# A change to a kernel

A Trainium2 kernel in Tile. Each change is traced through the code before it is run; then its result is given, and at the end why.

## The inputs

From the reference program:

~~~python
kernel_name = 'mk_seq_preln_d4_jaxref_r8_2dfd1f'
~~~

The reference program's inputs, by name, type and shape:

~~~text
L0_attn_x: float32 [4, 1024, 128]
L0_attn_Wq: float32 [128, 128]
L0_attn_Wk: float32 [128, 128]
L0_attn_Wv: float32 [128, 128]
L0_attn_Wb: float32 [128, 8]
L0_attn_ln_w: float32 [128]
L0_attn_ln_b: float32 [128]
L0_ffn_W1: float32 [128, 512]
L0_ffn_b1: float32 [512]
L0_ffn_quantum_phases: float32 [512]
L0_ffn_quantum_weights_real: float32 [512]
L0_ffn_quantum_weights_imag: float32 [512]
L0_ffn_W2: float32 [512, 128]
L0_ffn_b2: float32 [128]
L1_attn_W_Q: float32 [128, 128]
L1_attn_W_KV: float32 [128, 256]
L1_attn_W1: float32 [128, 128]
L1_attn_b1: float32 [128]
L1_attn_W2: float32 [128, 128]
L1_attn_b2: float32 [128]
L1_ffn_gate_w: float32 [128, 8]
L1_ffn_gate_b: float32 [8]
L1_ffn_expert_w: float32 [8, 128, 128]
L1_ffn_expert_b: float32 [8, 128]
L2_attn_Wq: float32 [128, 128]
L2_attn_bq: float32 [128]
L2_attn_Wk: float32 [128, 128]
L2_attn_bk: float32 [128]
L2_attn_Wv: float32 [128, 1024]
L2_attn_bv: float32 [1024]
L2_attn_gamma: float32 [128]
L2_attn_beta: float32 [128]
L2_ffn_W_r: float32 [128, 128]
L2_ffn_W_k: float32 [128, 128]
L2_ffn_W_v: float32 [128, 128]
L2_ffn_mu_r: float32 [128]
L2_ffn_mu_k: float32 [128]
L3_attn_q_w: float32 [128, 128]
L3_attn_k_w: float32 [128, 128]
L3_attn_v_w: float32 [128, 128]
L3_attn_out_w: float32 [128, 128]
L3_attn_out_b: float32 [128]
L3_ffn_w_gate: float32 [8, 128]
L3_ffn_w1: float32 [8, 128, 64]
L3_ffn_w2: float32 [8, 64, 128]
L3_ffn_w3: float32 [8, 128, 64]
L3_ffn_sw1: float32 [128, 128]
L3_ffn_sw2: float32 [128, 128]
L3_ffn_sw3: float32 [128, 128]
L3_ffn_expert_bias: float32 [8]
~~~

## The kernel

This version passes the check below. Parts that the changes do not touch are left out, as marked.

~~~python
import math
from contextlib import ExitStack
import concourse.bass as bass
import concourse.tile as tile
from concourse import mybir
from concourse._compat import with_exitstack
from concourse.masks import make_identity
F32 = mybir.dt.float32
AF = mybir.ActivationFunctionType
ALU = mybir.AluOpType
AX = mybir.AxisListType
PSUM = bass.MemoryType.PSUM
P = 128
NB, SEQ, D = 4, 1024, 128
TPB = SEQ // P
NT = NB * TPB
# ... lines 17 to 20 left out
class Net:
    def __init__(self, ctx, tc, w, out):
# ... lines 23 to 25 left out
        self.const = ctx.enter_context(tc.tile_pool(name="const", bufs=1))
# ... lines 27 to 30 left out
        self.ones = self.const.tile([P, P], F32, tag="ones", name="ones")
        nc.vector.memset(self.ones, 1.0)
# ... lines 33 to 36 left out
        self.ahead = {}
# ... lines 38 to 57 left out
    def tok(self, t, n=P):
# ... lines 59 to 72 left out
    def layernorm(self, twice=None):
        tc = self.tc
        with tc.tile_pool(name="ln", bufs=2) as pool, tc.tile_pool(name="ln_ps", bufs=4, space=PSUM) as ps:
# ... lines 76 to 81 left out
    def ln_moments(self, pool, b, twice=None):
        nc = self.nc
        if b not in self.ahead:
            self.ln_sums(pool, b)
        s, q = self.ahead.pop(b)
# ... lines 87 to 101 left out
    def ln_roots(self, pool, bs):
        nc = self.nc
        for b in bs:
            if b not in self.ahead:
                self.ln_sums(pool, b)
        for b in bs:
            del self.ahead[b]
# ... lines 109 to 114 left out
    def ln_sums(self, pool, b):
# ... lines 116 to 121 left out
        self.ahead[b] = s, q
# ... lines 123 to 141 left out
    def ln_scale(self, pool, ps, b, by, twice=None):
        nc = self.nc
        xn = pool.tile([P, TPB, D], F32, tag="xn", name="xn")
        self.ln_rows(xn, b, by)
        for n in range(TPB // 4):
            tp = ps.tile([P, 4, P], F32, tag="tp", name="tp")
            for i in range(4):
                nc.tensor.transpose(tp[:, i, :], xn[:, 4 * n + i, :], self.ident)
            dst = self.tok(b * TPB + 4 * n, 512)
            src_ = tp.rearrange("p a b -> p (a b)")
            if twice is not None:
                nc.scalar.activation(dst, src_, AF.Identity, bias=twice[1], scale=twice[0])
            else:
                nc.scalar.copy(dst, src_)
    def add_bias(self, t, bias):
        xs = self.x[:, t : t + 4, :]
        self.nc.gpsimd.tensor_add(xs, xs, bias.unsqueeze(1).to_broadcast([P, 4, D]))
    def add_four(self, t, ps):
        xs = self.x[:, t : t + 4, :]
        self.nc.vector.tensor_add(xs, ps, xs)
    def add_x(self, t, ps):
        self.nc.vector.tensor_add(self.x[:, t, :], ps, self.x[:, t, :])
    def l0_attn_load(self):
        nc = self.nc
        w = self.const.tile([P, 264], F32, tag="wkvb", name="wkvb")
        nc.sync.dma_start(w[:, 0:128], self.w["L0_attn_Wk"])
        nc.sync.dma_start(w[:, 128:256], self.w["L0_attn_Wv"])
        nc.sync.dma_start(w[:, 256:264], self.w["L0_attn_Wb"])
        self.l0 = (w, self.mat("L0_attn_Wq"), self.spread("L0_attn_ln_w"), self.spread("L0_attn_ln_b"))
    def l0_attn(self):
        nc, tc = self.nc, self.tc
        wkvb, wq, ln_w, ln_b = self.l0
        H, HD, C = 8, 16, 32
        NS, LAG = SEQ // C, 15
        PARTS = (1, 4, 8, 12, 16, 20, 24, 28, 31)
        mm = nc.tensor.matmul
        tok = self.xnT.rearrange("p (c r) -> p c r", r=P)
        with ExitStack() as c_:
            one = c_.enter_context(tc.tile_pool(name="dn1", bufs=1))
            two = c_.enter_context(tc.tile_pool(name="dn2", bufs=2))
            dram = c_.enter_context(tc.tile_pool(name="dnd", bufs=1, space=bass.MemoryType.DRAM))
            ld = dram.tile([NS, NB, H, C, C], F32, tag="ld", name="ld")
            td = dram.tile([NS, NB, H, C, C], F32, tag="td", name="td")
            od = dram.tile([NB, SEQ, D], F32, tag="od", name="od")
            def ring(n, shape, tag):
                ts = [one.tile(shape, F32, tag=f"{tag}{i}", name=f"{tag}{i}") for i in range(n)]
                for t in ts:
                    nc.gpsimd.memset(t, 0.0)
                return ts
            def band(a, mul, off, n, rep):
                for base, m in ((0, 1), (n - 1, -1)):
                    nc.gpsimd.affine_select(
                        out=a, in_=a, compare_op=ALU.is_ge, fill=0.0, base=base,
                        pattern=[[-m * n, mul]] + ([[0, rep]] if rep else []), channel_multiplier=m,
                    )
            vk = one.tile([P, NS, H, 2 * HD], F32, tag="vk", name="vk")
            beta = one.tile([P, NS, H], F32, tag="beta", name="beta")
            rn = one.tile([P, NS, H], F32, tag="rn", name="rn")
            kns = ring(LAG + 2, [P, H, C], "kn")
            tbs = ring(4, [P, H, P], "tb")
            wqp = self.padded(one, "wqp", wq, H, HD)
            ups = ring(2, [P, H, C], "uP")
            Ss = ring(2, [P, 2, NB, 64], "S")
            pick = one.tile([P, 4, HD], F32, tag="pick", name="pick")
            nc.vector.tensor_copy(pick, self.ident.rearrange("p (j v) -> p j v", j=4)[:, :, 0:HD])
            for S in Ss:
                nc.vector.tensor_scalar_mul(
                    S.rearrange("p g b (j v) -> p (g b) j v", j=4),
                    self.ident.rearrange("p (j v) -> p j v", j=4)[:, :, HD:].unsqueeze(1).to_broadcast([P, 2 * NB, 4, HD]),
                    -1.0,
                )
            bb = one.tile([P, NB], F32, tag="bb", name="bb")
            nc.gpsimd.memset(bb, 1.0)
            band(bb, NB, 0, C, 0)
            nbb = one.tile([P, NB], F32, tag="nbb", name="nbb")
            nc.gpsimd.tensor_scalar_mul(nbb, bb, -1.0)
            upper = one.tile([P, P], F32, tag="upper", name="upper")
            nc.gpsimd.memset(upper, 1.0)
            band(upper.rearrange("p (b i) -> p b i", b=NB), NB, 0, C, C)
            nc.gpsimd.affine_select(
                out=upper, in_=upper, compare_op=ALU.is_ge, fill=0.0, base=0,
# ... lines 223 to 229 stand in the diff
            )
            def heads(a):
                return a.rearrange("p (h d) -> p h d", h=H)
            def spread(a):
                return a.unsqueeze(2).to_broadcast([P, H, HD])
            with tc.tile_pool(name="dnl", bufs=NB) as ln, tc.tile_pool(name="dnp", bufs=3, space=PSUM) as pp_, tc.tile_pool(
                name="dnx", bufs=2, space=PSUM
            ) as ps:
                st = [self.stats(ln, self.x[:, b * TPB : (b + 1) * TPB, :], TPB) for b in range(NB)]
                for i in range(TPB):
                    c4 = slice(4 * i, 4 * i + 4)
                    tp = ps.tile([P, NB, P], F32, tag="tp", name="tp")
                    for b in range(NB):
                        xn = ln.tile([P, D], F32, tag="xn", name="xn")
                        self.norm(ln, xn, self.x[:, b * TPB + i, :], *st[b], i)
                        nc.tensor.transpose(tp[:, b, :], xn, self.ident)
                    nc.scalar.copy(
                        tok[:, c4].rearrange("p c (b t) -> p b c t", b=NB), tp.rearrange("p b (c t) -> p b c t", c=4)
                    )
                    for c in (4 * i, 4 * i + 2):
                        c2 = slice(c, c + 2)
                        pp = pp_.tile([P, 2, 512], F32, tag="pp", name="pp")
                        for j in range(2):
                            mm(pp[:, j, 0:264], lhsT=tok[:, c + j], rhs=wkvb, start=True, stop=True)
                        sg = two.tile([P, 2, 136], F32, tag="sg", name="sg")
                        nc.scalar.activation(sg, pp[:, :, 128:264], AF.Sigmoid)
                        v = two.tile([P, 256], F32, tag="pr", name="v", bufs=4).rearrange("p (c d) -> p c d", c=2)
                        nc.vector.tensor_mul(v, pp[:, :, 128:256], sg[:, :, 0:128])
                        nc.scalar.copy(vk[:, c2, :, 0:HD], pp[:, :, 0:128].rearrange("p c (h d) -> p c h d", h=H))
                        nc.vector.tensor_copy(beta[:, c2, :], sg[:, :, 128:136])
                        sh = [P, 2, H, HD]
                        nc.gpsimd.tensor_mul(
                            vk[:, c2, :, HD:], v.rearrange("p c (h d) -> p c h d", h=H),
                            sg[:, :, 128:136].unsqueeze(3).to_broadcast(sh),
                        )
                        sq = two.tile([P, 256], F32, tag="pr", name="sq", bufs=4).rearrange("p (c h d) -> p c h d", c=2, h=H)
                        nc.gpsimd.tensor_mul(sq, vk[:, c2, :, 0:HD], vk[:, c2, :, 0:HD])
                        nc.vector.tensor_reduce(rn[:, c2, :], sq, axis=AX.X, op=ALU.add)
                nc.scalar.activation(rn, rn, AF.Sqrt)
                for cs in (slice(0, 4), slice(4, NS)):
                    nc.vector.tensor_scalar_max(rn[:, cs, :], rn[:, cs, :], 1e-12)
                    nc.vector.reciprocal(rn[:, cs, :], rn[:, cs, :])
            psc = c_.enter_context(tc.tile_pool(name="dns", bufs=1, space=PSUM))
            ptp = c_.enter_context(tc.tile_pool(name="dnt", bufs=1, space=PSUM))
            psp = c_.enter_context(tc.tile_pool(name="dnu", bufs=1, space=PSUM))
            psm = c_.enter_context(tc.tile_pool(name="dnm", bufs=2, space=PSUM))
            c_.enter_context(tc.manual_schedule())
            sp = psp.tile([P, 2, NB, 64], F32, tag="sp", name="sp")
# ... lines 278 to 284 stand in the diff
                for g in range(2):
                    for j in range(4):
                        hr = slice(32 * j, 32 * j + 32)
                        mm(sc[:, j, g * P : g * P + P], lhsT=w[hr, g, :], rhs=r[hr, g, :], start=True, stop=True)
                return sc.rearrange("p j (g t) -> p j g t", g=2)
            def flip(c):
                kn = kns[c % len(kns)]
                nc.gpsimd.tensor_mul(kn[:, :, 0:HD], vk[:, c, :, 0:HD], spread(rn[:, c, :]))
                nc.gpsimd.tensor_mul(vk[:, c, :, 0:HD], kn[:, :, 0:HD], spread(beta[:, c, :]))
                tp = ptp.tile([P, 2, 2, P], F32, tag="tp", name="tp")
                for i, t in enumerate((kn, vk[:, c])):
                    for g in range(2):
                        nc.tensor.transpose(
                            tp[:, i, g, :], t[:, 4 * g : 4 * g + 4, :].rearrange("p a b -> p (a b)"), self.ident
                        )
                yield
                kt = two.tile([P, 2, P], F32, tag="kt", name="kt", bufs=LAG + 1)
                nc.scalar.copy(kt, tp[:, 0])
                bt = two.tile([P, 2, P], F32, tag="bt", name="bt", bufs=3)
                nc.scalar.copy(bt, tp[:, 1])
                kT[c] = (kt, bt)
            def gram(c):
                kt, bt = kT[c]
                sc = score(kt, bt, 0)
                yield
                kk = two.tile([P, H, P], F32, tag="kk", name="kk")
                nc.scalar.copy(kk.rearrange("p (j g) t -> p j g t", g=2), sc)
                for b in range(NB):
                    r = slice(C * b, C * b + C)
                    nc.sync.dma_start(ld[c, b].rearrange("h s t -> s h t"), kk[r, :, r])
                if c % 4 == 3:
# ... lines 316 to 338 stand in the diff
                    runs = [r for r in runs if next(r, self) is not self]
                    yield
            def fetch(c):
                tb = tbs[c % len(tbs)]
                for b in range(NB):
                    r = slice(C * b, C * b + C)
# ... lines 345 to 351 stand in the diff
                    rhs=tok[:, 4 * n : 4 * n + 4], start=True, stop=True,
                )
                nc.scalar.copy(qs[n][:, :, g, :], pq.rearrange("p (c t) -> p c t", c=4))
            def apply(c):
                tb = tbs[c % len(tbs)]
                wp = psm.tile([P, 2, P], F32, tag="sm", name="wp")
                for g in range(2):
                    for j in range(4):
                        mm(
                            wp[32 * j : 32 * j + 32, g, :], lhsT=vk[:, c, 4 * g + j, :], rhs=tb[:, 2 * j + g, :],
                            start=True, stop=True,
                        )
                return wp
            def with_state(out, w, g, start=True):
                for b in range(NB):
                    r = slice(C * b, C * b + C)
                    mm(out[r, g, :], lhsT=w[:, g, r], rhs=Ss[c % 2][:, g, b, :], start=start, stop=True, skip_group_check=not start)
            def attend(c):
                sc = score(kT[c][0], qs[c // 4][:, c % 4], 1)
                mt = two.tile([P, H, P], F32, tag="mt", name="mt")
                nc.vector.tensor_mul(
                    mt.rearrange("p (j g) t -> p j g t", g=2), sc,
                    upper.unsqueeze(1).unsqueeze(2).to_broadcast([P, 4, 2, P]),
                )
                del kT[c]
                return mt
            outs = {}
            def of(n):
                return self.x.rearrange("p (b t) d -> p t b d", b=NB)[:, n]
            def reload(n):
                o = two.tile([P, NB, D], F32, tag="on", name="on", bufs=3)
                nc.sync.dma_start(o, od[:, n * P : (n + 1) * P, :].rearrange("b p d -> p b d"))
                outs[n] = [o]
            def moments(n):
                o = outs[n][0]
                mv = two.tile([P, NB, 2], F32, tag="mv", name="mv", bufs=3)
                for b in range(NB):
                    st = two.tile([P, 6], F32, tag="st", name="st", bufs=4)
                    nc.vector.bn_stats(st, o[:, b, :])
                    nc.vector.bn_aggr(mv[:, b, :], st)
                outs[n].append(mv)
            def root(n):
                rs = two.tile([P, NB], F32, tag="rs", name="rs")
                nc.scalar.activation(rs, outs[n][1][:, :, 1], AF.Sqrt, bias=self.eps)
                outs[n].append(rs)
            def norm(n):
                o, mv, rs = outs.pop(n)
                nc.vector.reciprocal(rs, rs)
                for b in range(NB):
                    nc.vector.scalar_tensor_tensor(o[:, b, :], o[:, b, :], mv[:, b, 0:1], ln_w, ALU.subtract, ALU.mult)
                    xs = of(n)[:, b, :]
                    nc.vector.scalar_tensor_tensor(xs, o[:, b, :], rs[:, b : b + 1], xs, ALU.mult, ALU.add)
            def next_moments(n):
# ... lines 405 to 413 stand in the diff
                n, part = divmod(slot + 10, 4)
                cut = by_turns([solve(n - i, part + 4 * i) for i in (1, 0) if 0 <= n - i < NS // 4])
                run = 0 <= c < NS
                ahead = []
                if 0 <= c + 2 < NS:
                    fetch(c + 2)
                for _ in cut:
                    pass
                if run:
                    mt = late.pop(c)
                    up = psm.tile([P, 2, 64], F32, tag="sm", name="up")
                    for g in range(2):
                        with_state(up, wus.pop(c) if g else wus[c], g)
                if 0 <= c + LAG + 1 < NS:
                    ahead.append(flip(c + LAG + 1))
                if 0 <= c + LAG < NS:
# ... lines 430 to 435 stand in the diff
                        nc.scalar.mul(ux[:, :, b, :], up, nbb[:, b : b + 1])
                for step in ahead[0:1]:
                    next(step, None)
                if run:
                    u = ups[c % 2]
                    nc.scalar.mul(u[:, :, 0:HD], heads(up.rearrange("p g d -> p (g d)")), -1.0)
                for step in ahead[1:]:
                    next(step, None)
                if slot - 2 in reloads:
                    root(reloads.index(slot - 2))
                if run:
                    for g in range(2):
                        mm(
                            sp[:, g].rearrange("p a b -> p (a b)"),
                            lhsT=kns[c % len(kns)][:, 4 * g : 4 * g + 4, :].rearrange("p a b -> p (a b)"),
                            rhs=ux[:, g].rearrange("p a b -> p (a b)"), start=False, stop=True, skip_group_check=True,
                        )
                    if c + 1 < NS:
                        for j in range(4):
                            r, d = slice(32 * j, 32 * j + HD), slice(HD * j, HD * j + HD)
                            nc.scalar.copy(Ss[(c + 1) % 2][r, :, :, d], sp[r, :, :, d])
                new = apply(c + 1) if 0 <= c + 1 < NS else None
                if run:
                    oT = psm.tile([P, 2, P], F32, tag="sm", name="oT")
                    for g in range(2):
                        for j in range(4):
                            mm(
                                oT[32 * j : 32 * j + 32, g, :], lhsT=u[:, 4 * g + j, :], rhs=mt[:, 2 * j + g, :],
                                start=True, stop=True,
                            )
                    ot = two.tile([P, 2, P], F32, tag="ot", name="ot")
# ... lines 467 to 478 stand in the diff
                        with_state(op, qs[c // 4][:, c % 4], g, g == 0)
                    for g in range(2):
                        mm(
                            op[:, g, :], lhsT=ot[:, g, :], rhs=pick.rearrange("p j v -> p (j v)"),
                            start=False, stop=True, skip_group_check=True,
                        )
                    o = two.tile([P, D], F32, tag="o", name="o")
                    nc.scalar.copy(o, op.rearrange("p g d -> p (g d)"))
                    nc.sync.dma_start(od[:, c * C : (c + 1) * C, :], o)
                if 0 <= slot < TPB:
                    nc.gpsimd.tensor_add(of(slot), of(slot), ln_b.unsqueeze(1).to_broadcast([P, NB, D]))
                if slot in reloads:
                    reload(reloads.index(slot))
                if slot - 1 in reloads:
                    moments(reloads.index(slot - 1))
                if slot - 2 in reloads:
                    norm(reloads.index(slot - 2))
                if slot - 3 in reloads:
                    next_moments(reloads.index(slot - 3))
    def l0_ffn_load(self):
        W2 = self.w["L0_ffn_W2"]
        self.f0 = dict(
            W1=self.mat("L0_ffn_W1"),
            W2=self.load("L0_ffn_W2", W2.rearrange("(c p) d -> p c d", p=P), [P, 4, D]),
            b1=self.mat("L0_ffn_b1"), th=self.mat("L0_ffn_quantum_phases"),
            wr=self.mat("L0_ffn_quantum_weights_real"), wi=self.mat("L0_ffn_quantum_weights_imag"),
            b2=self.spread("L0_ffn_b2"),
        )
    def turns(self, pool, r, shape):
        nc = self.nc
        n = pool.tile(shape, F32, tag="rnd", name="rnd")
        nc.vector.tensor_scalar(n, r, MAGIC, MAGIC, ALU.add, ALU.subtract)
        nc.vector.tensor_sub(r, r, n)
    def l0_ffn(self, behind):
        nc, tc, f = self.nc, self.tc, self.f0
        NF = 4
        INV = 1.0 / (2.0 * math.pi)
        TWO_PI = 6.283185
        with ExitStack() as c_:
            ln = c_.enter_context(tc.tile_pool(name="f0l", bufs=2))
            few = c_.enter_context(tc.tile_pool(name="f0m", bufs=4))
            lps = c_.enter_context(tc.tile_pool(name="f0q", bufs=2, space=PSUM))
            two = c_.enter_context(tc.tile_pool(name="f0", bufs=3))
            one = c_.enter_context(tc.tile_pool(name="f0c", bufs=1))
            ph = c_.enter_context(tc.tile_pool(name="f0h", bufs=3, space=PSUM))
            po = c_.enter_context(tc.tile_pool(name="f0o", bufs=2, space=PSUM))
            pk = c_.enter_context(tc.tile_pool(name="f0k", bufs=1, space=PSUM))
            ang = one.tile([P, 3, NF], F32, tag="ang", name="ang")
            sc = one.tile([P, 2, NF], F32, tag="sc", name="sc")
            co = one.tile([P, NF], F32, tag="co", name="co")
            def angles():
                nc.vector.tensor_scalar_mul(ang[:, 1, :], f["th"], INV)
                nc.vector.tensor_scalar(ang[:, 2, :], f["th"], INV, 0.25, ALU.mult, ALU.add)
                nc.vector.scalar_tensor_tensor(ang[:, 0, :], f["b1"], 0.1, f["th"], ALU.mult, ALU.add)
                nc.vector.tensor_scalar_mul(ang[:, 0, :], ang[:, 0, :], INV)
                self.turns(one, ang, [P, 3, NF])
                nc.scalar.activation(sc, ang[:, 1:3, :], AF.Sin, scale=TWO_PI)
                nc.vector.tensor_mul(co, sc[:, 1, :], f["wr"])
                nc.vector.tensor_mul(sc[:, 0, :], sc[:, 0, :], f["wi"])
                nc.vector.tensor_add(co, co, sc[:, 0, :])
                nc.vector.scalar_tensor_tensor(co, co, 0.1, f["wi"], ALU.mult, ALU.mult)
            def chunk(n):
                act = two.tile([P, NF, 512], F32, tag="act", name="act")
                for c in range(NF):
                    hp = ph.tile([P, 512], F32, tag="hp", name="hp")
                    nc.tensor.matmul(
                        hp, lhsT=f["W1"][:, c * P : (c + 1) * P], rhs=self.tok(4 * n, 512), start=True, stop=True
                    )
                    r = two.tile([P, 512], F32, tag="r", name="r")
                    nc.scalar.activation(r, hp, AF.Identity, bias=ang[:, 0, c : c + 1], scale=0.1 * INV)
                    self.turns(two, r, [P, 512])
                    s = two.tile([P, 512], F32, tag="s", name="s")
                    nc.scalar.activation(s, r, AF.Sin, scale=TWO_PI)
                    nc.vector.scalar_tensor_tensor(s, s, co[:, c : c + 1], hp, ALU.mult, ALU.add)
                    nc.scalar.activation(act[:, c, :], s, AF.Relu, bias=f["b1"][:, c : c + 1])
                self.add_bias(4 * n, f["b2"])
                op = po.tile([P, 4, D], F32, tag="op", name="op")
                for i in range(4):
                    for c in range(NF):
                        nc.tensor.matmul(
# ... lines 559 to 564 left out
            self.ahead = {b: None for b in range(NB)}
# ... lines 566 to 593 left out
    def l1_attn(self):
# ... lines 595 to 598 left out
        with ExitStack() as c_:
            one = c_.enter_context(tc.tile_pool(name="l1c", bufs=1))
            CH = P // NB
            kT = one.tile([P, SEQ // CH, NB, CH], F32, tag="kT", name="kT")
            vT = one.tile([P, SEQ // CH, NB, CH], F32, tag="vT", name="vT")
            mask = one.tile([P, P], F32, tag="mask", name="mask")
            def project(bs, few, ln, lps, ps):
# ... lines 606 to 608 left out
                for b, m in zip(bs, by):
                    self.ln_scale(ln, lps, b, m)
                    for s in range(0, SEQ, 512):
                        for dst, cols in ((kT, slice(0, 128)), (vT, slice(128, 256))):
                            pp = ps.tile([P, 512], F32, tag="pp" if ps.name == "f0k" else "hp", name="pp")
                            nc.tensor.matmul(
                                pp, lhsT=wkv[:, cols], rhs=self.tok(b * TPB + s // P, 512), start=True, stop=True
# ... lines 616 to 618 left out
                            if dst is kT:
                                nc.vector.tensor_copy(at, px)
                            else:
                                nc.scalar.copy(at, px)
            self.l0_ffn(project)
            bad = self.l1_rounds(one, kT, vT, mask)
            many = nc.values_load(bad[0:1, 0:1], min_val=0, max_val=1)
            with tc.If(many > 0):
                self.l1_steps(kT, vT)
        with tc.tile_pool(name="l1o", bufs=2) as two, tc.tile_pool(name="l1q", bufs=2, space=PSUM) as ps:
# ... lines 629 to 631 left out
            nc.scalar.copy(wqT, tp)
# ... lines 633 to 635 left out
            nc.scalar.copy(qw, wp)
            b2p = ps.tile([1, D], F32, tag="two", name="b2p", bufs=1)
# ... lines 638 to 640 left out
            bp = ps.tile([P, D], F32, tag="two", name="bp", bufs=1)
            nc.tensor.matmul(bp, lhsT=self.ones[0:1, :], rhs=b2r, start=True, stop=True)
            b2 = two.tile([P, D], F32, tag="b2", name="b2", bufs=1)
            nc.vector.tensor_copy(b2, bp)
            for n in range(NB * SEQ // 512):
                hp = ps.tile([P, 512], F32, tag="hp", name="hp")
                nc.tensor.matmul(hp, lhsT=qw, rhs=self.tok(4 * n, 512), start=True, stop=True)
# ... lines 648 to 665 left out
    def l1_rounds(self, keep, kT, vT, mask):
# ... lines 667 to 670 left out
        CH, ITERS = P // NB, 3
        TOL = 2.0 ** -17
        NC = SEQ // CH
        mm = nc.tensor.matmul
        bad = keep.tile([1, 1], mybir.dt.int32, tag="bad", name="bad")
        with ExitStack() as c_:
# ... lines 677 to 694 left out
            class Chunk:
                ident = self.ident
                def __init__(self, c):
                    self.c = c
                    self.k, self.v = (t[:, c].rearrange("p b t -> p (b t)") for t in (kT, vT))
# ... lines 700 to 702 left out
                    self.all = two.tile([P, ITERS + 2, 2, P], F32, tag="all", name="all", bufs=3)
                def gram(self):
                    self.gp = sq(pgr, "gr")
                    mm(self.gp, lhsT=self.k, rhs=self.k, start=True, stop=True)
# ... lines 707 to 709 left out
                def k_rows(self):
# ... lines 711 to 713 left out
                    nc.scalar.copy(self.kr, tp)
                def h_corr(self, first):
                    if first:
                        self.hp = sq(php, "hp")
                    mm(self.hp, lhsT=self.dh, rhs=self.gam, start=first, stop=not first)
                def h_main(self, start, stop):
                    if start:
                        self.hp = sq(php, "hp")
                    mm(self.hp, lhsT=W1, rhs=self.k, start=start, stop=stop)
# ... lines 723 to 727 left out
                def dy_gram(self):
                    ep = sq(pgr, "gr")
                    mm(ep, lhsT=self.dy, rhs=self.dy, start=True, stop=True)
                    self.dlt = sq(two, "dlt")
                    nc.vector.tensor_mul(self.dlt, ep, mask)
                def y_corr(self):
                    self.yp = sq(pyp, "yp")
                    mm(self.yp, lhsT=self.dr, rhs=self.lam, start=True, stop=False)
                def y_main(self, start=False):
                    if start:
                        self.yp = sq(pgr, "gr")
                    mm(self.yp, lhsT=W2, rhs=self.a, start=start, stop=True)
# ... lines 740 to 742 left out
                def a_rows(self):
# ... lines 744 to 748 left out
                    nc.scalar.copy(self.ar[:, 0:P], ta)
# ... lines 750 to 755 left out
                def a_gram(self):
                    self.lp = sq(pgr, "gr")
                    mm(self.lp, lhsT=self.a, rhs=self.a, start=True, stop=True)
# ... lines 759 to 761 left out
                def dp_corr(self):
                    self.dp = sq(pyp, "dp")
                    mm(self.dp, lhsT=self.dlt, rhs=self.last_ar[:, 0:P], start=True, stop=False)
                def dp_main(self, start=False):
                    if start:
                        self.dp = sq(pgr, "gr")
                    mm(self.dp, lhsT=self.dy, rhs=W2T, start=start, stop=True)
                    self.dh = self.all[:, self.n, 0, :]
                    nc.vector.scalar_tensor_tensor(self.dh, self.m, 1.0, self.dp, ALU.add, ALU.mult)
                def dy_rows(self, pool=php, tag="hp"):
                    td = sq(pool, tag)
                    nc.tensor.transpose(td, self.dy, self.ident)
                    self.dr = self.all[:, self.n, 1, :]
                    nc.scalar.copy(self.dr, td)
# ... lines 776 to 803 left out
            for c in range(NC):
                a = Chunk(c + 1) if c + 1 < NC else None
                def ahead(what, *args):
# ... lines 807 to 817 left out
                ahead("h_main", True, True)
                ahead("act")
# ... lines 820 to 830 left out
                ahead("y_main", True)
# ... lines 832 to 834 left out
                ahead("error")
# ... lines 836 to 839 left out
                ahead("k_rows")
                q.dp_main()
                q.dy_rows()
                ahead("a_rows")
                ahead("t_rows")
                ahead("gram")
                ahead("gamma")
                u1 = sq(pyp, "dp")
                mm(u1, lhsT=q.kr, rhs=q.dh, start=True, stop=True)
                update(W1, u1)
                ahead("slope")
                ahead("dp_main", True)
                ahead("dy_rows")
                u2 = sq(pyp, "yp")
                mm(u2, lhsT=q.ar[:, 0:P], rhs=q.dr, start=True, stop=True)
                ahead("h_main", True, False)
                ub = ptr.tile([P, 2], F32, tag="tr", name="ub")
                mm(ub, lhsT=q.dh, rhs=both, start=True, stop=True)
                update(BB, ub)
                update(W2, u2)
                ahead("a_gram")
                ahead("lamb")
                ahead("h_corr", False)
                u3 = ptr.tile([P, 129], F32, tag="tr", name="u3")
                mm(u3, lhsT=q.dr, rhs=q.ar, start=True, stop=True)
# ... lines 865 to 869 left out
            mm(tp, lhsT=self.ones[:, 0:1], rhs=most.rearrange("p c i q -> p (c i q)"), start=True, stop=True)
# ... lines 871 to 884 left out
    def l1_steps(self, kT, vT):
        nc, tc = self.nc, self.tc
        wb1, wb2 = self.l1[:2]
        CH = P // NB
        self.l1_weights(wb1, wb2)
        with tc.tile_pool(name="stc", bufs=1) as one, tc.tile_pool(name="st", bufs=2) as two, tc.tile_pool(
            name="sts", bufs=1, space=PSUM
        ) as ps:
            with tc.For_i(0, SEQ * NB, P) as i:
                chunk = []
                for t, tag in ((kT, "kc"), (vT, "vc")):
# ... lines 896 to 899 left out
                    chunk.append(tc_)
                for j in range(CH):
                    self.l1_step(ps, two, *(t[:, j, :] for t in chunk))
    def l1_step(self, ps, sb, k, v):
# ... lines 904 to 909 left out
        def step(w, u):
# ... lines 911 to 929 left out
        nc.scalar.copy(rows[:, :, 0:P], rp)
# ... lines 931 to 937 left out
        step(W1, u1)
        ub = ps.tile([P, 1], F32, tag="ub", name="ub")
        nc.tensor.matmul(ub, lhsT=dh, rhs=self.ones[0:NB, 0:1], start=True, stop=True)
        step(B1, ub)
        u2 = ps.tile([P, P], F32, tag="u2", name="u2")
        nc.tensor.matmul(u2, lhsT=ar, rhs=dr, start=True, stop=True)
        step(W2, u2)
        u3 = ps.tile([P, 129], F32, tag="u3", name="u3")
        nc.tensor.matmul(u3, lhsT=dr, rhs=rows[:, 0, :], start=True, stop=True)
        step(W2TB, u3)
# ... lines 948 to 953 left out
    def gates(self, pool, psum, w, bias, t0=0, n=NT):
        nc, E = self.nc, 8
        gp = psum.tile([P, n, E], F32, tag="gp", name="gp", bufs=1)
        for t in range(n):
            nc.tensor.matmul(gp[:, t, :], lhsT=self.tok(t0 + t), rhs=w, start=True, stop=True)
# ... lines 959 to 961 left out
        else:
            nc.vector.tensor_add(g, gp, bias.unsqueeze(1).to_broadcast([P, n, E]))
        r = pool.tile([P, n], F32, tag="gr", name="gr")
        rb = r.unsqueeze(2).to_broadcast([P, n, E])
# ... lines 966 to 972 left out
    def l1_ffn(self):
        nc, tc = self.nc, self.tc
        gw, gb, ew = self.f1
        E, OWN = 8, 5
        with ExitStack() as c:
# ... lines 978 to 986 left out
            def weights(b):
# ... lines 988 to 997 left out
                nc.vector.tensor_mul(g, g, sm.unsqueeze(2).to_broadcast([P, TPB, E]))
                return g
            def biases(b, g):
# ... lines 1001 to 1003 left out
                nc.scalar.copy(gT, ap)
# ... lines 1005 to 1011 left out
            def tile_of(t, g):
                xs = self.x[:, t, :]
                eps = []
                for h in range(2):
                    ep = ps.tile([P, 4, D], F32, tag="ep", name="ep", bufs=3)
                    nc.tensor.matmul(
                        ep.rearrange("p a b -> p (a b)"), lhsT=self.tok(t),
                        rhs=ew[:, 4 * h : 4 * h + 4, :].rearrange("p a b -> p (a b)"), start=True, stop=True,
                    )
                    eps.append(ep)
                sc = two.tile([P, E - OWN, D], F32, tag="sc", name="sc")
                for e in range(OWN, E):
                    nc.scalar.mul(sc[:, e - OWN, :], eps[e // 4][:, e % 4, :], g[:, e : e + 1])
# ... lines 1025 to 1030 left out
            for b in range(NB):
# ... lines 1032 to 1034 left out
                for i in range(TPB):
                    tile_of(b * TPB + i, g[:, i, :])
                    if i == TPB // 2 and b + 1 < NB:
                        ahead = weights(b + 1)
                g = ahead
# ... lines 1040 to 1045 left out
    def attentions(self):
# ... lines 1047 to 1049 left out
        TURNS = 2 * TPB
        LAG = 11
# ... lines 1052 to 1060 left out
        with ExitStack() as c:
            one = c.enter_context(tc.tile_pool(name="at1", bufs=1))
            two = c.enter_context(tc.tile_pool(name="at2", bufs=2))
            dram = c.enter_context(tc.tile_pool(name="atd", bufs=1, space=bass.MemoryType.DRAM))
# ... lines 1065 to 1071 left out
            nc.tensor.matmul(vp, lhsT=self.ones[0:1, :], rhs=row, start=True, stop=True)
# ... lines 1073 to 1080 left out
            ones = one.tile([1, 4, 32], F32, tag="ones1", name="ones1")
            nc.gpsimd.memset(ones, 0.0)
            nc.gpsimd.memset(ones[:, :, ONE : ONE + 1], 1.0)
            cp = sm.tile([P, 1], F32, tag="sm", name="cp")
            nc.tensor.matmul(
                cp, lhsT=ones.rearrange("p a b -> p (a b)"), rhs=self.ones[0:1, 0:1], start=True, stop=True
# ... lines 1087 to 1098 left out
            def ready(i):
                nc.gpsimd.memset(qring[i], 0.0)
                nc.scalar.copy(kring[i], col.to_broadcast([P, SEQ]))
# ... lines 1102 to 1111 left out
            batch = [dict() for _ in range(2 * NB)]
            for m, st in enumerate(state):
                L = st["L"] = two_ if m < three.first else three
                st["b"], st["g"] = divmod(m - L.first, L.G)
                st["n"] = st["b"] + (NB if L is three else 0)
                st["ba"] = batch[st["n"]]
                st["ba"].update(L=L, b=st["b"], first=m - st["g"])
            c.enter_context(tc.manual_schedule())
            def pair(name):
                return [pap.tile([P, 512], F32, tag="pa", name=name) for _ in range(2)]
# ... lines 1122 to 1133 left out
            def value(n):
                ba = batch[n]
                L, b = ba["L"], ba["b"]
                pv = products("pv", lambda i: self.tok(b * TPB + i), L.wv)
                cut = TPB // 2 * L.H
                v = [vring[n % 2][:, i * cut : i * cut + cut, 0 : L.HD] for i in range(2)]
                pv = [p.rearrange("p (i d) -> p i d", d=L.HD) for p in pv]
                nc.scalar.copy(v[0], pv[0])
                if L is three:
                    nc.vector.tensor_copy(v[1], pv[1])
                    return
                row = vrow.rearrange("p (h d) -> p h d", h=L.H).unsqueeze(1).to_broadcast([P, 4, L.H, L.HD])
                v4, p4 = ([t.rearrange("p (i h) d -> p i h d", h=L.H) for t in ts] for ts in (v, pv))
                nc.gpsimd.tensor_add(v4[0], v4[0], row)
                if n < 2:
                    nc.scalar.copy(v[1], pv[1])
# ... lines 1150 to 1152 left out
            def project(n, name):
                ba = batch[n]
                L, b = ba["L"], ba["b"]
                w_, col_ = (L.wk, L.kcol) if name == "k" else (L.wq, L.qcol)
                ba[name] = t = wide(name)
                pp = pair("pp")
                for i in range(2):
                    nc.tensor.matmul(pp[i], lhsT=w_, rhs=self.tok(b * TPB + 4 * i, 512), start=True, stop=True)
                lo, hi = halves(t)
                if col_ is None:
                    nc.scalar.copy(lo, pp[0])
# ... lines 1164 to 1170 left out
            def spread(m, name):
                st = state[m]
                t, src, L = st[name], st["ba"][name], st["L"]
                for j in range(4):
                    h = 4 * st["g"] + j
                    nc.sync.dma_start(t[32 * j : 32 * j + L.HD, :], src[h * L.HD : (h + 1) * L.HD, :])
                if name == "q" and m >= 3:
                    nc.sync.dma_start(
                        t[ONE : P : 32, :].rearrange("p (a b) -> p a b", a=4),
                        zero[0:4].unsqueeze(1).to_broadcast([4, 4, 256]),
                    )
                    if three.first <= m < three.first + 3:
                        for j in range(4):
                            nc.sync.dma_start(
                                t[32 * j + L.HD : 32 * j + ONE, :].rearrange("p (a b) -> p a b", a=4),
                                zero.unsqueeze(1).to_broadcast([8, 4, 256]),
# ... lines 1187 to 1192 left out
            def negate(m, h):
                st = state[m]
                bm, nm = st["bm"][h], nms[h]
                if st["L"] is two_:
# ... lines 1197 to 1220 left out
            def correct(m, h):
                st = state[m]
                cr = st["ba"]["corr"][:, 4 * h : 4 * h + 4, 4 * st["g"] : 4 * st["g"] + 4]
                nc.scalar.activation(cr, cr, AF.Exp, scale=st["L"].scale)
# ... lines 1225 to 1239 left out
            def block_maxima(st, out, n, ps):
                if st["L"] is three and n == 1:
# ... lines 1242 to 1246 left out
            def scan_alone(m, turn):
# ... lines 1248 to 1250 left out
                banks = [bank() for _ in range(4)] if n else pair("pa") + pair("pa")
# ... lines 1252 to 1259 left out
            def weigh(m, turn, js, banks):
                st = state[m]
                n, kc = turn // TPB, turn % TPB
                es = st.setdefault("es", {})
# ... lines 1264 to 1271 left out
                def exps():
                    for j, pb in zip(js, banks):
                        nc.scalar.activation(es[turn][:, j, :], pb, AF.Exp, scale=st["L"].scale)
# ... lines 1275 to 1277 left out
            def gather(m, turn, alone):
                st = state[m]
                g, H = st["g"], st["L"].H
# ... lines 1281 to 1295 left out
                elif kc == 0:
                    nc.scalar.copy(own, po)
                else:
                    part = two.tile([P, 512], F32, tag="part", name="part", bufs=3)
                    nc.scalar.copy(part, po)
                    nc.gpsimd.tensor_add(own, own, part)
            jobs = {}
            def at(turn, rnd, what, *args):
                jobs.setdefault((turn, rnd), []).append((what, args))
            def collect(m):
                st = state[m]
                ba, g, L = st["ba"], st["g"], st["L"]
                if g == 0:
                    ba["o"], ba["s"] = wide("oc"), two.tile([16, SEQ], F32, tag="sc", name="sc", bufs=1)
                for j in range(4):
                    h = 4 * g + j
                    nc.sync.dma_start(ba["o"][h * L.HD : (h + 1) * L.HD, :], st["oT"][32 * j : 32 * j + L.HD, :])
                    nc.sync.dma_start(ba["s"][h : h + 1, :], st["oT"][32 * j + ONE : 32 * j + ONE + 1, :])
            def heads(n):
# ... lines 1315 to 1326 left out
                def turn():
# ... lines 1328 to 1330 left out
                    for i in range(2):
                        own = slice(4 * i, 4 * i + 4)
                        nc.vector.tensor_mul(
                            ob.rearrange("p h r d -> p r h d")[:, own], tp[i].rearrange("p (r h d) -> p r h d", r=4, h=H),
                            rec[:, own].unsqueeze(3).to_broadcast([P, 4, H, HD]),
# ... lines 1336 to 1338 left out
            def mixed_heads(n):
# ... lines 1340 to 1347 left out
                def weights():
# ... lines 1349 to 1354 left out
                    nc.gpsimd.tensor_add(xs, xs, a3["bo"].unsqueeze(1).to_broadcast([P, TPB, D]))
                def turn():
                    tp = turned("tp2", lambda i: o[:, i * P : i * P + P])
                    for i, s in enumerate(four):
                        nc.vector.tensor_mul(
                            att[:, s].rearrange("p i (h d) -> p i h d", h=H), tp[i].rearrange("p (i h d) -> p i h d", i=4, h=H),
                            rec[:, s].unsqueeze(3).to_broadcast([P, 4, H, HD]),
                        )
                def back():
                    tp = [t.rearrange("p (i d) -> p i d", i=4) for t in turned("tp3", lambda i: att[:, i, :])]
                    nc.scalar.copy(oo[:, 0:4], tp[0])
# ... lines 1366 to 1409 left out
            def flip(b, key):
                tp = turned("lt", lambda i: key["xn"][:, i, :])
                nc.scalar.copy(self.tok(b * TPB, 512), tp[0])
                nc.vector.tensor_copy(self.tok(b * TPB + 4, 512), tp[1])
            def shift(b, key, step, half):
                gp = nc.gpsimd
                xb = self.tok(b * TPB, SEQ)
                if (step, half) == (0, 0):
# ... lines 1418 to 1422 left out
                if step == 0:
# ... lines 1424 to 1426 left out
                elif step == 1:
                    gp.tensor_scalar(r[:, full], k[:, full], mr, None, ALU.mult)
                elif step == 2:
                    gp.tensor_add(r[:, own], r[:, own], xb[:, prev])
                elif step == 3:
# ... lines 1432 to 1459 left out
            def finish(n):
                for i, step in enumerate((heads if n < NB else mixed_heads)(n)):
                    at(batch[n]["last"] + LAG + 21 + 2 * i, 1, step)
            for n in range(2 * NB):
                L, t = batch[n]["L"], batch[n]["first"] * TURNS
                batch[n]["last"] = u = t + (L.G - 1) * TURNS
# ... lines 1466 to 1527 left out
            def flipped(b):
                tp = turned("lt", lambda i: normed[b][:, i, :])
                nc.scalar.copy(self.tok(b * TPB, 512), tp[0])
                nc.vector.tensor_copy(self.tok(b * TPB + 4, 512), tp[1])
# ... lines 1532 to 1590 left out
    def ranks(self, pool, s, n):
# ... lines 1592 to 1594 left out
        for i in range(n):
            for r, op in ((slice(0, i), ALU.is_ge), (slice(i + 1, n), ALU.is_gt)):
                if r.stop > r.start:
                    sh = [P, NT, r.stop - r.start]
                    nc.vector.tensor_tensor(c[:, :, i, r], s[:, :, r], s[:, :, i : i + 1].to_broadcast(sh), op)
# ... lines 1600 to 1602 left out
    def l3_ffn(self):
        nc, tc, f = self.nc, self.tc, self.f3
        E, HID = 8, 64
        self.layernorm()
        with ExitStack() as c:
# ... lines 1608 to 1610 left out
            def shared(n):
                gp = ps.tile([P, 512], F32, tag="pa", name="gp_")
                nc.tensor.matmul(gp, lhsT=f["s1"], rhs=self.tok(4 * n, 512), start=True, stop=True)
                up = ps.tile([P, 512], F32, tag="pb", name="up")
                nc.tensor.matmul(up, lhsT=f["s3"], rhs=self.tok(4 * n, 512), start=True, stop=True)
# ... lines 1616 to 1629 left out
            nc.vector.tensor_add(s, score, f["bias"].unsqueeze(1).to_broadcast([P, NT, E]))
# ... lines 1631 to 1650 left out
            part = one.tile([P, E], F32, tag="part", name="part")
            nc.vector.tensor_reduce(part, hot.rearrange("p t j e -> p e (t j)"), axis=AX.X, op=ALU.add)
            cp = ps.tile([P, E], F32, tag="pd", name="cp", bufs=1)
            nc.tensor.matmul(cp, lhsT=self.ones, rhs=part, start=True, stop=True)
# ... lines 1655 to 1664 left out
            nc.vector.tensor_tensor(
                past[:, :, 1:], rows.rearrange("p t j -> p (t j)").unsqueeze(2).to_broadcast([P, NT * 2, E]),
                ends.unsqueeze(1).to_broadcast([P, NT * 2, E]), ALU.is_ge,
# ... lines 1668 to 1672 left out
            sh = [P, 8, E, E]
            for q in range(0, NT * 2, 8):
                nc.vector.tensor_mul(
                    z[:, q : q + 8], span[:, q : q + 8].unsqueeze(3).to_broadcast(sh),
                    hot.rearrange("p t j e -> p (t j) e")[:, q : q + 8].unsqueeze(2).to_broadcast(sh),
# ... lines 1678 to 1691 left out
            for q in range(NT * 2 // 4):
# ... lines 1693 to 1700 left out
                nc.scalar.copy(zT, zp)
# ... lines 1702 to 1707 left out
                nc.vector.tensor_mul(
                    ri, rp.rearrange("p i a b -> p i (a b)"),
                    wf[:, 4 * q : 4 * q + 4].unsqueeze(2).to_broadcast([P, 4, 2 * HID]),
# ... lines 1711 to 1732 left out
    def run(self):
# ... lines 1734 to 1737 left out
        self.const = self.ctx.enter_context(tc.tile_pool(name="const2", bufs=1))
# ... lines 1739 to 1749 left out
def tile_net(ctx: ExitStack, tc: tile.TileContext, w, out: bass.AP):
    Net(ctx, tc, w, out).run()
def kernel(**inputs):
# ... lines 1753 to 1756 left out
    for name in ("b1", "quantum_phases", "quantum_weights_real", "quantum_weights_imag"):
        name = "L0_ffn_" + name
        laid[name] = np.asarray(laid[name]).reshape(4, P).T
# ... lines 1760 to 1762 left out
    ):
        laid[name + "T"] = np.asarray(laid[name]).T
# ... lines 1765 to 1777 left out
~~~

## The check

Each version is built for the chip and then run in the instruction-level simulator with its race detector on. The run must end, and the outputs must be finite and agree with the reference within bounds. A version can fail by a data race, a semaphore race, a deadlock, NaN or inf, wrong values, a read of memory that it has not written, or a refusal by the build. The simulator fills memory that was never written with NaN and refuses most reads of bytes that still belong to an earlier tile. Tile gives a tile its slot at its first write; tiles of one tag take their slots in the order in which the code first writes them, while other ready work may be reordered; a deadlock over slots is found when the kernel is built.

## Change 1, to the kernel above

~~~diff
--- before.py
+++ after.py
@@ -223,7 +223,7 @@
                 pattern=[[1, P]], channel_multiplier=-1,
             )
             above = one.tile([P, C, C], F32, tag="above", name="above")
-            nc.gpsimd.memset(above, -1.0)
+            nc.gpsimd.memset(above, 1.0)
             nc.gpsimd.affine_select(
                 out=above, in_=above, compare_op=ALU.is_gt, fill=0.0, base=0,
                 pattern=[[-1, C], [1, C]], channel_multiplier=0,
@@ -278,7 +278,7 @@
             z = ups[0].rearrange("p a b -> p (a b)")
             for g in range(2):
                 mm(sp[:, g].rearrange("p a b -> p (a b)"), lhsT=z[:, 0:P], rhs=z, start=g == 0, stop=True, skip_group_check=True)
-            kT, qs, Ls, Ts, late = {}, {}, {}, {}, {}
+            kT, qs, Ls, late = {}, {}, {}, {}
             wide = psc.tile([P, 4, 512], F32, tag="sc", name="wide")
             def score(w, r, use):
                 sc = wide[:, :, 2 * P * use : 2 * P * use + 2 * P]
@@ -316,23 +316,21 @@
                     Ls[c // 4] = L = two.tile([P, C, C], F32, tag="L", name="L", bufs=3)
                     nc.sync.dma_start(L, ld[c - 3 : c + 1].rearrange("c b h s t -> (c b h) s t"))
             def solve(n, part):
-                if part == 0:
-                    Ts[n] = two.tile([P, C, C], F32, tag="T", name="T", bufs=3)
-                    nc.vector.tensor_mul(Ts[n], Ls[n], above)
-                T, L = Ts[n], Ls[n]
+                L = Ls[n]
                 for j in range(PARTS[part], PARTS[part + 1]):
                     yield
                     sh = [P, j, C - 1 - j]
                     pr = two.tile([P, 256], F32, tag="pr", name="pr", bufs=4)
                     pv = pr[:, 0 : sh[1] * sh[2]].rearrange("p (a b) -> p a b", a=sh[1])
                     nc.vector.tensor_mul(
-                        pv, T[:, 0:j, j : j + 1].to_broadcast(sh), L[:, j : j + 1, j + 1 :].to_broadcast(sh)
+                        pv, L[:, 0:j, j : j + 1].to_broadcast(sh), L[:, j : j + 1, j + 1 :].to_broadcast(sh)
                     )
                     yield
-                    nc.vector.tensor_sub(T[:, 0:j, j + 1 :], T[:, 0:j, j + 1 :], pv)
+                    nc.vector.tensor_sub(L[:, 0:j, j + 1 :], L[:, 0:j, j + 1 :], pv)
                 if part == 7:
-                    nc.vector.memset(T.rearrange("p a b -> p (a b)")[:, 0 : C * C : C + 1], 1.0)
-                    nc.sync.dma_start(td[4 * n : 4 * n + 4].rearrange("c b h s t -> (c b h) s t"), T)
+                    nc.vector.tensor_mul(L, L, above)
+                    nc.vector.memset(L.rearrange("p a b -> p (a b)")[:, 0 : C * C : C + 1], -1.0)
+                    nc.sync.dma_start(td[4 * n : 4 * n + 4].rearrange("c b h s t -> (c b h) s t"), L)
                     del Ls[n]
             def by_turns(runs):
                 while runs:
@@ -345,7 +343,7 @@
                     nc.sync.dma_start(tb[r, :, r], td[c, b].rearrange("h s t -> s h t"))
             def query(n, g):
                 if g == 0:
-                    qs[n] = two.tile([P, 4, 2, P], F32, tag="qp", name="qp")
+                    qs[n] = two.tile([P, 4, 2, P], F32, tag="qp", name="qp", bufs=5)
                 pq = ptp.tile([P, 2, 2, P], F32, tag="tp", name="pq").rearrange("p a b c -> p (a b c)")
                 mm(
                     pq, lhsT=wqp[:, 4 * g : 4 * g + 4, :].rearrange("p a b -> p (a b)"),
@@ -405,9 +403,12 @@
                 for b in range(NB):
                     nc.vector.bn_stats(self.st0[:, b, n, :], of(n)[:, b, :])
             wus = {}
-            def every(k):
-                n = (slot - k) // 4
-                return (n,) if (slot - k) % 4 == 0 and 0 <= n < NS // 4 else ()
+            asks = {16 + i: [(5 + i // 2, i % 2)] for i in range(6)}
+            for i in range(10):
+                asks.setdefault(i - 10, []).append(divmod(i, 2))
+            def hold():
+                pq = ptp.tile([P, 2, 2, P], F32, tag="tp", name="hold").rearrange("p a b c -> p (a b c)")
+                mm(pq, lhsT=self.ones, rhs=tok[:, 0:4], start=True, stop=True)
             reloads = [NS - TPB - 1 + i for i in range(TPB - 1)] + [NS]
             for slot in range(-LAG - 1, NS + 4):
                 c = slot
@@ -430,6 +431,11 @@
                     ahead.append(gram(c + LAG))
                 for step in ahead:
                     next(step)
+                if c in asks:
+                    for n_, g in asks[c]:
+                        query(n_, g)
+                if run and not ahead and c not in asks:
+                    hold()
                 if run:
                     ux = two.tile([P, 2, NB, 64], F32, tag="ux", name="ux")
                     for b in range(NB):
@@ -467,12 +473,9 @@
                     nc.scalar.copy(ot, oT)
                 if new is not None:
                     wus[c + 1] = wu = two.tile([P, 2, P], F32, tag="wu", name="wu")
-                    nc.scalar.copy(wu, new)
+                    nc.scalar.mul(wu, new, -1.0)
                 if 0 <= c + 2 < NS:
                     late[c + 2] = attend(c + 2)
-                for g in range(2):
-                    for i in every(g - 4):
-                        query(i, g)
                 if run:
                     op = psm.tile([P, 2, 64], F32, tag="sm", name="op")
                     for g in range(2):
~~~

### Trace

1. The diff, hunk by hunk.
 - `above` (tag "above", [P,32,32]) is filled with +1 where it was -1.
 - The dict `Ts` goes.
 - `solve` drops tag "T" (bufs=3), eliminates inside `L`, masks at part 7, sets the diagonal to -1 and stores `L` to `td`.
 - `qp` goes from 2 buffers to 5.
 - `every` goes; `asks` and `hold` come. `hold` writes a "tp" tile of `ptp`.
 - In the slot loop, `query` and `hold` calls now stand after `for step in ahead: next(step)` and before `ux`.
 - `wu` becomes `nc.scalar.mul(wu, new, -1.0)`, and the late `query` loop is removed.

2. Algebra of the in-place solve. The old recurrence is T[a,b] = -L[a,b] - sum T[a,j]L[j,b]. With M = -T it reads M[a,b] = L[a,b] - sum M[a,j]L[j,b], which is the new update. Does row j still hold the original L when step j reads `L[:, j : j + 1, j + 1 :]`? Step j' changes only rows 0:j', so row j changes first at step j+1. At j=1, row 0 changes in columns 2..31 and row 1 is only read. At j=15, rows 0..14 change. At j=30, rows 0..29 change in column 31. Row j is original each time.

3. Signs. The part-7 mask keeps b > a with factor 1, leaving M above the diagonal and 0 elsewhere; the lower entries are finite because the DMA from `ld` fills all of L. The diagonal becomes -1, so `td` holds -T. `fetch` puts it in `tb`, `apply` gives -(vk product), and the `wu` multiply by -1 restores the sign. The printed lines send `apply`'s result only to `new`, and `new` only to `wu`. The values agree. The scalar multiply reads PSUM and writes fp32 SBUF, which the Trainium skill's PSUM page allows for ScalarE.

4. Lifetime of L with bufs=3. L[n] is loaded at the gram with c+15 = 4n+3, slot 4n-12. Parts 0..7 run at slots 4n-10 to 4n-3, and the store follows at 4n-3. L[n+3] is loaded at slot 4n, after that store in the code. `fetch(4n)` runs at slot 4n-2, after the store. No cycle arises here.

5. Space. `qp` is 4*2*128*4 = 4096 B per buffer, so three more add 12288 B. "T" was 32*32*4 = 4096 B times 3, which removes 12288 B. Net growth is zero.

6. Contents and order of `asks`. Slots -10..-1 ask (0,0),(0,1) up to (4,0),(4,1). Slots 16..21 ask (5,0) up to (7,1). First reads by `attend(c + 2)`: n=0 at slot -2, n=4 at 14, n=5 at 18, n=6 at 22, n=7 at 26. Every one follows both halves of its query. The sixth `qp` tile (n=5, slot 16) takes the buffer of n=0, whose last read is at slot 3; n=6 at slot 18 replaces n=1, last read at 7; n=7 at slot 20 replaces n=2, last read at 11. These waits close.

7. The PSUM tag "tp" of `ptp`. The pool has `bufs=1`, and [P,2,2,P] fp32 is 2048 B, one bank. Its users are `flip`'s `tp`, `query`'s `pq` and `hold`'s `pq`. Is the bank free when each is first written?
 - Slot -10: `0 <= c + LAG + 1` gives 6, so `flip(6)` is in `ahead`; `gram(5)` is second.
 - `for step in ahead: next(step)` runs `flip(6)` to its `yield`. Four transposes have written `tp`; its readers `nc.scalar.copy(kt, tp[:, 0])` and `nc.scalar.copy(bt, tp[:, 1])` lie beyond that yield.
 - `asks[-10]` then calls `query(0, 0)`. Its `mm(pq, ...)` is the first write of another tile of the tag, so it needs the only slot. That slot is released after all accessors of `tp`, both copies included.
 - `query` also issues `nc.scalar.copy(qs[n][:, :, g, :], pq...)` on ScalarE.
 - Only then does `for step in ahead[0:1]: next(step, None)` issue the kt and bt copies, on ScalarE too.

8. Can the kt and bt copies overtake? `c_.enter_context(tc.manual_schedule())` stands before this loop, and the code hand-places generator halves to set the order. Under issue in code order, PE's `mm(pq)` waits for the bt copy, the bt copy stands behind the `qs` copy on ScalarE, and the `qs` copy waits for `mm(pq)`. The Trainium skill's PSUM page describes the ScalarE queue as strict FIFO, so hardware would not untie it. If ready work could be reordered despite manual scheduling, the two copies could go first and the cycle would vanish; the name and use of the context speak against that.

9. Comparison with the removed placement. The old loop called `query` after `late[c + 2] = attend(c + 2)`, by which point `ahead[0:1]` had been advanced and both readers of `tp` were issued. Its waits pointed backwards only. The new place inverts this at all ten slots -10..-1, since `flip` is present for c from -16 to 15.

10. A second bank to escape to? The pools `psc` 4, `ptp` 1, `psp` 1 and `psm` 2 make 8 banks, and `ptp` itself says bufs=1. None exists.

11. Slots 16..21 and `hold`. From slot 16 `c + 16 < 32` fails, so no flip holds the bank; at slot 16 `ahead` holds only `gram(31)`, which uses `wide`. `hold` runs at slots 22..31, with `ones` and `tok` both fully written and 512 output columns in one bank. Its tile has no reader and is released after its own matmul. These are harmless.

12. Weighing. The algebra, the `qp` ring, L's lifetime and space hold. The one fault is the "tp" slot: at slot -10 `query(0, 0)` asks for the single bank between `flip(6)`'s transposes and its copies. With code-order scheduling that is a certain circular wait, expected as a slot deadlock at build. The remaining doubt is how far manual scheduling lets the later copies pass.

Verdict before the run: it deadlocks (chance of passing: 14 in 100).

### Result

The version deadlocked.

~~~text
DeadlockException: Deadlock detected!
Tile pq_800 (needed by I-801, InstMatmult from kernel.py::348) is waiting for a slot of tag 'tp' of pool 'dnt' (bufs=1); all of that tag's slots are held by tp_786.
If the tiles on a line above must be live at the same time, raise bufs= for their tag or give some of them another tag.
  line 1777, in kernel: with tile.TileContext(nc) as tc:
~~~

## Trying a fix

Step 7 found it: `pq_800`, first written by `mm` at line 348, is `query(0, 0)`'s tile, and `tp_786` is the `flip(6)` tile still holding `dnt`'s only slot. The queries must follow `ahead[0:1]`, where both copies are issued; `hold` meets no open flip.

~~~diff
--- before.py
+++ after.py
@@ -432,7 +432,4 @@
                 for step in ahead:
                     next(step)
-                if c in asks:
-                    for n_, g in asks[c]:
-                        query(n_, g)
                 if run and not ahead and c not in asks:
                     hold()
@@ -443,4 +440,7 @@
                 for step in ahead[0:1]:
                     next(step, None)
+                if c in asks:
+                    for n_, g in asks[c]:
+                        query(n_, g)
                 if run:
                     u = ups[c % 2]
~~~

At slots -10 to -1 both copies of the flip now precede `query`, and the `qs` copy precedes the next flip, so every wait on the bank points backwards. The five `qp` buffers and the first reads at slots -2, 14, 18, 22 and 26 are unaffected. No space is added. The remaining risk is a fault of the in-place solve or of `hold` that the build stop hid; the recurrence and signs check out, so passing is likely. Chance of passing: 90 in 100.

The patched version passed the check.

The pass confirms that moving the queries removes the circular wait, and that no further fault hid behind it for the check; neither the in-place solve nor `hold` was tested alone, and the patched version was not run on a chip. The patch cures the fault. "The queries must follow" binds at slots -10 to -1 only; at 16 to 21 no flip is open, and the `qs` copy gives up its place ahead of the `ux` multiplies.

## Why change 1 failed

The rule is that a tile's only slot comes free once all its accessors are placed, and under `tc.manual_schedule()` a reader placed later in the code does not move ahead of an earlier instruction on its own engine, here the `qs` copy, which needs the write that waits for the slot. Its first half comes from the message and the code, its second from the deadlock itself. Before the change, `query` stood after `attend`, behind both copies of the flip, so its wait pointed backwards.

On a chip. The build stops while the instructions are being ordered, so no program exists and nothing reaches a chip.

The trace in hindsight. Step 7 decided it and holds, and step 9 gave the reason why the old placement was safe. Recounted: asks fall in slots -10 to -1 and 16 to 21, flips run in slots -16 to 15, `hold` runs in 22 to 31, the pools take 4+1+1+2 = 8 banks, and the `qp` growth of 12288 B equals the removed "T". The doubt left open in step 8, whether the two copies could go first under `tc.manual_schedule()`, is settled: they did not. Steps 2 to 6 and 11 fit the pass of the patched version, which keeps those lines; the build stop had left them unrun. No step rested on left-out lines.

To carry over. When a tile's first write is moved in a manually scheduled section, check whether every slot of its tag is at that point held by a tile that still has an access later in the code, for instance in the half of a generator that has not yet run.
